# A change to a kernel

A Trainium2 kernel in Tile for eight cores. Each change is traced through the code before it is run; then its result is given, and at the end why.

## The inputs

From the reference program:

~~~python
kernel_name = 'mk_conv_preact_d2_conv_nhwc768_r2_1bedc6'
~~~

The reference program's inputs, by name, type and shape, before any split over the cores:

~~~text
x: bfloat16 [2, 48, 48, 384]
L0_conv_registers: bfloat16 [16, 384]
L0_conv_qkv_w: bfloat16 [1152, 384]
L0_conv_qkv_b: bfloat16 [1152]
L0_conv_out_w: bfloat16 [384, 384]
L0_conv_out_b: bfloat16 [384]
L1_conv_router_w: bfloat16 [4, 384]
L1_conv_router_b: bfloat16 [4]
L1_conv_fc1_w: bfloat16 [4, 96, 384]
L1_conv_fc1_b: bfloat16 [4, 96]
L1_conv_fc2_w: bfloat16 [4, 384, 96]
L1_conv_fc2_b: bfloat16 [4, 384]
~~~

## The kernel

This version passes the check below.

~~~python
import numpy as np
from concourse import mybir, bass
from concourse.libnrt import get_dma_mask_from_physical, PhysicalAddress, logical_to_physical_core_id
BF = mybir.dt.bfloat16
F32 = mybir.dt.float32
ACT = mybir.ActivationFunctionType
ALU = mybir.AluOpType
AX = mybir.AxisListType
POOL = mybir.EngineType.Pool
NPB = mybir.dt.np(BF)
NEG = -1.0e30
G = [list(range(8))]
SCALE = 1.0 / float(np.sqrt(np.float32(32.0)))
KS = [0, 7, 14, 21, 28, 35, 41]
SN = [126] * 5 + [108, 126]
HALF = [[(0, 0, 10), (1, 4, 17), (2, 11, 24), (3, 18, 24)],
        [(3, 24, 31), (4, 25, 38), (5, 32, 44), (6, 38, 48)]]
def input_shard_spec():
    return {"x": ("core_a", ("core_b", "hbm"), None, None)}
def _clip(v, lo, hi):
    return max(lo, min(hi, v))
def _consts():
    bfc = np.zeros((128, 606), np.float32)
    bfc[:, 0:128] = np.eye(128)
    for j in range(4):
        for kc in range(7):
            for kr in range(18):
                bfc[32 * j + kr, 128 + kc * 18 + kr] = 1
                bfc[32 * j + 18 + kc, 128 + kc * 18 + kr] = 1
    r = np.arange(128)
    bfc[0:96, 510:606] = np.eye(96)
    bfc[96, 510:606] = 1
    bfc[:, 254:382] = ((r[:, None] % 64) // 16 == r[None, :] // 32)
    bfc[:, 382:510] = (r[:, None] // 32 == np.arange(128)[None, :] % 64 // 16)
    fc = np.zeros((128, 144), np.float32)
    fc[:, 0:128] = (r[:, None] // 4 == r[None, :] // 4) / (2304.0 * 12)
    for a in range(4):
        fc[:, 128 + 4 * a:128 + 4 * a + a] = -1e-37
    mr = np.zeros((4, 128, 1008), np.float32)
    for p in range(4):
        A = np.full((18, 12), NEG)
        for q in range(12):
            s = _clip(12 * p + q - 3, 0, 41)
            for kr in range(18):
                if kr < 12:
                    R = 12 * p + kr
                elif kr < 15:
                    R = 12 * p + 12 + kr - 12 if p < 3 else -1
                else:
                    R = 12 * p - 3 + kr - 15 if p > 0 else -1
                if s <= R < s + 7:
                    A[kr, q] = 0
        col = 0
        for half in HALF:
            for t, a, b in half:
                for qc in range(a, b):
                    s = _clip(qc - 3, 0, 41)
                    for j in range(4):
                        mr[p, 32 * j:32 * j + 18, col:col + 12] = A
                        for i in range(7):
                            ok = s <= KS[t] + i < s + 7
                            mr[p, 32 * j + 18 + i, col:col + 12] = 0 if ok else NEG
                    col += 12
        assert col == 1008
    return bfc.astype(NPB), fc, mr.astype(NPB)
def _target(arm, r):
    node = arm.node_id_4
    ph = logical_to_physical_core_id(arm.logical - arm.logical % 8 + r, node)
    return ph, PhysicalAddress.from_phys(ph, node_id=node)
def kernel(tc, ins, outs):
    nc = tc.nc
    out = outs[0]
    xf = ins["x"][:].rearrange("b h w c -> (b h w) c")
    of = out[:].rearrange("b h w c -> (b h w) c")
    bfc_np, fc_np, mr_np = _consts()
    bfc_d = nc.inline_tensor(bfc_np, name="bfc_d")
    fc_d = nc.inline_tensor(fc_np, name="fc_d")
    mr_d = nc.inline_tensor(mr_np, name="mr_d")
    V, A, P, T, S = nc.vector, nc.scalar, nc.gpsimd, nc.tensor, nc.sync
    ET = mybir.EngineType
    with (
        tc.sbuf_pool(name="cst", bufs=1) as cst,
        tc.sbuf_pool(name="wk", bufs=1) as wk,
        tc.sbuf_pool(name="rot", bufs=2) as rot,
        tc.psum_pool(name="ps", bufs=2) as pp,
    ):
        def psS():
            return pp.tile([128, 2, 512], F32, name="pS", tag="s", bufs=2)
        def psM():
            return pp.tile([128, 512], F32, name="pM", tag="mm", bufs=2)
        def psO(tag):
            return pp.tile([128, 512], F32, name="p" + tag, tag=tag, bufs=1)
        def wide(p):
            return p[:].rearrange("p a b -> p (a b)").bitcast(BF)
        bfc = cst.tile([128, 606], BF, name="bfc")
        wn = cst.tile([128, 9, 384], BF, name="wn")
        xt = cst.tile([97, 6, 384], BF, name="xt")
        xh = cst.tile([96, 4, 384], BF, name="xh")
        brow = cst.tile([12, 128], BF, name="brow")
        rg = cst.tile([16, 384], BF, name="rg")
        fc = cst.tile([128, 144], F32, name="fc")
        mr = cst.tile([128, 1008], BF, name="mr")
        won = cst.tile([128, 3, 384], BF, name="won")
        f1n = cst.tile([128, 3, 384], BF, name="f1n")
        f2n = cst.tile([128, 3, 4, 96], BF, name="f2n")
        rw = cst.tile([4, 384], BF, name="rw")
        rb = cst.tile([1, 4], BF, name="rb")
        rb6 = cst.tile([1, 6, 4], BF, name="rb6")
        obp = cst.tile([128, 3], BF, name="obp")
        f2x = cst.tile([128, 384], BF, name="f2x")
        qw = ins["L0_conv_qkv_w"][:].rearrange("(t p) c -> p t c", p=128)
        S.dma_start(out=xt[0:96, :, :], in_=xf.rearrange("(i p) c -> p i c", p=96))
        A.preload_act_table_set("natural_log_exp_and_others")
        A.dma_start(out=bfc[:], in_=bfc_d[:])
        A.dma_start(out=wn[:, 0:2, :], in_=qw[:, 0:2, :])
        A.dma_start(out=wn[:, 2:4, :], in_=qw[:, 2:4, :])
        pid = S.partition_id()
        p4 = pid % 4
        P.dma_start(out=brow[0:9, :], in_=ins["L0_conv_qkv_b"][:].rearrange("(t p) -> t p", p=128))
        P.dma_start(out=rg[:], in_=ins["L0_conv_registers"][:])
        P.dma_start(out=fc[:], in_=fc_d[:])
        f2p = cst.tile([128, 3, 3, 128], BF, name="f2p")
        def perm_f2(ct):
            P.tensor_copy(f2p[:, ct].rearrange("p m (e r) -> p e m r", r=32), f2n[:, ct].rearrange("p e (m r) -> p e m r", r=32))
        ident = bfc[:, 0:128]
        maskL = bfc[:, 128:254]
        regm = bfc[:, 254:382]
        krm = bfc[:, 382:510]
        ident1 = bfc[0:97, 510:606]
        ones = cst.tile([128, 512], BF, name="ones")
        V.memset(ones[:], 1.0)
        half_ = cst.tile([128, 1], F32, name="mhalf")
        V.memset(half_[:], -0.5)
        def p3(ap, ct):
            return ap.rearrange("p (a t) -> p a t", t=3)[:, :, ct]
        xT = cst.tile([128, 3, 48, 18], BF, name="xT")
        bT = cst.tile([128, 9], F32, name="bT")
        b1 = cst.tile([128, 3], F32, name="b1")
        wT = cst.tile([128, 3, 1152], BF, name="wT")
        regT = cst.tile([128, 3, 16], BF, name="regT")
        woT = cst.tile([128, 3, 384], BF, name="woT")
        f1T = cst.tile([128, 3, 384], BF, name="f1T")
        f2T = cst.tile([128, 3, 384], BF, name="f2T")
        rwT = cst.tile([128, 3, 4], BF, name="rwT")
        kreg = cst.tile([128, 3, 128], BF, name="kreg")
        reg8 = cst.tile([128, 3, 8, 16], BF, name="reg8")
        vreg = cst.tile([128, 3, 128], BF, name="vreg")
        xn = cst.tile([128, 3, 48, 18], BF, name="xn")
        QT = cst.tile([128, 3, 576], BF, name="QT")
        KT = cst.tile([128, 3, 864], BF, name="KT")
        Vt = cst.tile([128, 7, 384], BF, name="Vt")
        OT = cst.tile([128, 3, 12, 48], BF, name="OT")
        x1 = cst.tile([128, 3, 12, 48], F32, name="x1")
        st1 = wk.tile([128, 3, 2], F32, name="st1")
        xsq = wk.tile([96, 6, 384], BF, name="xsq")
        st2 = wk.tile([128, 6, 2], F32, name="st2")
        racc = wk.tile([128, 288], F32, name="racc")
        P.memset(racc[:], 0.0)
        sqj = wk.tile([128, 288], BF, name="sqj")
        sqj2 = wk.tile([128, 288], BF, name="sqj2")
        b2 = wk.tile([128, 3], F32, name="b2")
        b2r = wk.tile([97, 384], BF, name="b2r")
        b2b = wk.tile([128, 3], BF, name="b2b")
        vb = wk.tile([128, 3], BF, name="vb")
        kcut = [0, 28, 48]
        ev1 = wk.tile([128, 8, 6], F32, name="ev1")
        halo = tc.collective(replica_groups=G, shared_outs=[xh[:], ev1[:]], sems=2)
        cc1 = halo.__enter__()
        for arm in tc.SwitchCoreId([POOL], n=256):
            me = arm.logical % 8
            my = int(arm) % 128
            nxt, prv = me // 4 * 4 + (me + 1) % 4, me // 4 * 4 + (me + 3) % 4
            tot = 0
            for to, j, k in ((nxt, 0, 4), (prv, 2, 0)):
                ph, pa = _target(arm, to)
                cc1.remote_dma(xh[:, j:j + 2], xt[0:96, k:k + 2], remote_sem=cc1.sems[0], pid=pa.pnc, routing_id=pa.rid, dma_engine_mask=get_dma_mask_from_physical(my, ph))
                tot += bin(get_dma_mask_from_physical(ph, my)).count("1")
            cc1.wait_inc(cc1.sems[0], tot, acquire=[xh[:]])
        order = tc.manual_schedule(engines={ET.PE, ET.DVE, ET.Activation, ET.Pool})
        def warm(n):
            pw = psO("o")
            for _ in range(n):
                T.matmul(pw[:], lhsT=ones[:, 0:128], rhs=ones[:], start=True, stop=True)
        def gn_send(st, tagn):
            n = 3 if tagn == "1" else 6
            ev = wk.tile([128, 8, 2 * n], F32, name="ev" + tagn)
            with tc.collective(replica_groups=G, shared_outs=[ev[:]], sems=1) as cc:
                (s,) = cc.sems
                inc = cc.remote_dma_broadcast_einops(ev[:], st[:].rearrange("p a b -> p (a b)"), remote_sem=s, repeat="R p f -> S p R f")
                cc.wait_inc(s, inc, acquire=[ev[:]])
            return ev
        def gn_finish(ev, tagn, gp):
            sm = wk.tile([128, 2], F32, name="sm" + tagn)
            V.tensor_reduce(sm[:], ev[:, bass.ds(b4, 4), :].rearrange("p r (c s) -> p s r c", s=2), axis=AX.XY, op=ALU.add)
            T.matmul(gp[:, 0:2], lhsT=fc[:, 0:128], rhs=sm[:], start=True, stop=True)
            sq = wk.tile([128, 1], F32, name="sq" + tagn)
            g2 = wk.tile([128, 1], F32, name="g2" + tagn)
            va = wk.tile([128, 1], F32, name="va" + tagn)
            rs = wk.tile([128, 1], F32, name="rs" + tagn)
            yield g2, rs
            if tagn == "1":
                V.tensor_scalar(g2[:], gp[:, 0:1], -1.0, None, op0=ALU.mult)
                V.tensor_tensor(sq[:], g2[:], g2[:], op=ALU.mult)
            else:
                A.activation(sq[:], gp[:, 0:1], ACT.Square)
            V.scalar_tensor_tensor(va[:], gp[:, 1:2], 1e-5, sq[:], op0=ALU.add, op1=ALU.subtract)
            if tagn != "1":
                V.tensor_scalar(g2[:], gp[:, 0:1], -1.0, None, op0=ALU.mult)
            P.tensor_tensor(rs[:], va[:], half_[:], op=ALU.pow)
            yield
        def wtrans(dst, src, eng):
            for ct in range(3):
                pm = psM()[:].bitcast(BF)
                for t in range(3):
                    T.transpose(pm[:, 128 * t:128 * t + 128], src(t, ct), ident)
                eng(dst[:, ct, :], pm[:, 0:384])
        with order:
            vp = V.partition_id()
            b4 = V.snap((vp // 4) * 4)
            def late_loads():
                P.tensor_copy(wn[0:1, 6:9, 0:1], st1[0:1, :, 0:1])
                S.dma_start(out=wn[:, 6:9, :], in_=qw[:, 6:9, :])
                for dst in (won[0:1, 0, 0:1], mr[0:1, 0:1], f1n[0:1, 0, 0:1]):
                    P.tensor_copy(dst, st1[0:1, 0, 0:1])
                P.tensor_copy(f2n[0:1, :, 0, 0:1], st1[0:1, :, 0:1])
                S.dma_start(out=mr[:], in_=mr_d[bass.ds(p4, 1), :, :].rearrange("o p c -> (o p) c"))
                S.dma_start(out=won[:], in_=ins["L0_conv_out_w"][:].rearrange("(t p) c -> p t c", p=128))
                S.dma_start(out=f1n[:], in_=ins["L1_conv_fc1_w"][:].rearrange("e h c -> (e h) c").rearrange("(t p) c -> p t c", p=128))
                for ct in range(3):
                    S.dma_start(out=f2n[:, ct], in_=ins["L1_conv_fc2_w"][:, 128 * ct:128 * ct + 128, :].rearrange("e p h -> p e h"))
                S.dma_start(out=obp[:], in_=ins["L0_conv_out_b"][:].rearrange("(p t) -> p t", t=3))
                S.dma_start(out=brow[9:12, :].rearrange("m (e r) -> m e r", r=32), in_=ins["L1_conv_fc1_b"][:].rearrange("e (m r) -> m e r", r=32))
                S.dma_start(out=rw[:], in_=ins["L1_conv_router_w"][:])
                P.memset(f2x[:], 0.0)
                S.dma_start(out=f2x[:].rearrange("(e r) c -> e r c", r=32)[:, 0, :], in_=ins["L1_conv_fc2_b"][:])
                S.dma_start(out=rb[:], in_=ins["L1_conv_router_b"][:].rearrange("(o e) -> o e", o=1))
            warm(6)
            V.tensor_copy(wn[0:1, 4:6, 0:1], xt[0:1, 0:2, 0:1])
            S.dma_start(out=wn[:, 4:6, :], in_=qw[:, 4:6, :])
            A.activation(xsq[:, 0:3], xt[0:96, 0:3], ACT.Square)
            V.tensor_tensor(xsq[:, 3:6], xt[0:96, 3:6], xt[0:96, 3:6], op=ALU.mult)
            sums = psO("d")
            for ct in range(3):
                for i in range(6):
                    T.matmul(sums[:, 2 * ct:2 * ct + 1], lhsT=p3(xt[0:96, i, :], ct), rhs=ones[0:96, 0:1], start=i == 0, stop=i == 5)
            warm(2)
            for ct in range(3):
                for i in (3, 4, 5, 0, 1, 2):
                    T.matmul(sums[:, 2 * ct + 1:2 * ct + 2], lhsT=p3(xsq[:, i, :], ct), rhs=ones[0:96, 0:1], start=i == 3, stop=i == 2)
            V.tensor_copy(st1[:].rearrange("p a b -> p (a b)"), sums[:, 0:6])
            cc1.remote_dma_broadcast_einops(ev1[:], st1[:].rearrange("p a b -> p (a b)"), remote_sem=cc1.sems[1], repeat="R p f -> S p R f")
            cc1.wait_inc(cc1.sems[1], 16, acquire=[ev1[:]])
            halo.__exit__(None, None, None)
            late_loads()
            px = [wide(psS()), wide(psS()), psO("o")[:].bitcast(BF)]
            for ct in range(3):
                for i in range(6):
                    T.transpose(px[ct][:, 96 * i:96 * i + 96], p3(xt[0:96, i, :], ct), ident[0:96, 0:96])
                (V.tensor_copy if ct == 1 else A.copy)(xT[:, ct, :, 0:12].rearrange("p k r -> p r k"), px[ct][:, 0:576].rearrange("p (r k) -> p r k", k=48))
            def wqk(ct, eng):
                pm = psM()[:].bitcast(BF)
                for t in range(4):
                    T.transpose(pm[:, 128 * t:128 * t + 128], p3(wn[:, t, :], ct), ident)
                eng(wT[:, ct, 0:512], pm[:, 0:512])
            def halo_t(ct, eng):
                for i, c0, q0, q1 in ((0, 672, 0, 96), (2, 576, 0, 96), (3, 672, 0, 48), (1, 768, 0, 96)):
                    T.transpose(px[ct][:, c0:c0 + q1 - q0], p3(xh[q0:q1, i, :], ct), ident[q0:q1, q0:q1])
                eng(xT[:, ct, :, 12:18].rearrange("p k r -> p r k"), px[ct][:, 576:864].rearrange("p (r k) -> p r k", k=48))
            wqk(0, V.tensor_copy)
            wqk(1, A.copy)
            halo_t(0, A.copy)
            gq = gn_finish(ev1, "1", sums[:, 16:18])
            g2, rs = next(gq)
            next(gq)
            halo_t(1, V.tensor_copy)
            halo_t(2, A.copy)
            wqk(2, V.tensor_copy)
            pm = psM()[:].bitcast(BF)
            T.transpose(pm[:, 0:9], brow[0:9, :], ident[0:9, 0:9])
            for c in range(3):
                T.transpose(pm[:, 16 + 16 * c:32 + 16 * c], p3(rg[:], c), ident[0:16, 0:16])
            V.tensor_copy(bT[:], pm[:, 0:9])
            A.copy(regT[:].rearrange("p a b -> p (a b)"), pm[:, 16:64])
            p45 = psM()[:].bitcast(BF)
            for c in range(3):
                for t in range(4, 6):
                    c0 = 256 * c + 128 * (t - 4)
                    T.transpose(p45[:, c0:c0 + 128], p3(wn[:, t, :], c), ident)
            A.copy(wT[:, :, 512:768], p45[:, 0:768].rearrange("p (c n) -> p c n", c=3))
            V.tensor_scalar(xn[:, :, 0:28, :], xT[:, :, 0:28, :], g2[:, 0:1], rs[:, 0:1], op0=ALU.add, op1=ALU.mult)
            P.tensor_scalar(xn[:, :, 28:48, :], xT[:, :, 28:48, :], g2[:, 0:1], rs[:, 0:1], op0=ALU.add, op1=ALU.mult)
            P.tensor_copy(reg8[:], regT[:].unsqueeze(2).to_broadcast([128, 3, 8, 16]))
            P.tensor_copy(vb[:], bT[:, 6:9])
            for ct in range(3):
                perm_f2(ct)
            P.tensor_copy(rb6[:], rb[:].unsqueeze(1).to_broadcast([1, 6, 4]))
            pk = psO("d")
            def reg_k():
                for g in range(3):
                    for ct in range(3):
                        T.matmul(pk[:, 16 * g:16 * g + 16], lhsT=wT[:, ct, 384 + 128 * g:512 + 128 * g], rhs=regT[:, ct, :], start=ct == 0, stop=ct == 2)
            def wv_t():
                px = wide(psS())
                for ct in range(3):
                    for t in range(6, 9):
                        c0 = 384 * ct + 128 * (t - 6)
                        T.transpose(px[:, c0:c0 + 128], p3(wn[:, t, :], ct), ident)
                A.copy(wT[:, :, 768:1152], px[:, 0:1152].rearrange("p (c n) -> p c n", c=3))
            def wo_t():
                for ct in range(3):
                    pm = psM()[:].bitcast(BF)
                    for t in range(3):
                        T.transpose(pm[:, 128 * t:128 * t + 128], won[:, t, 128 * ct:128 * ct + 128], ident)
                    V.tensor_copy(woT[:, ct, :], pm[:, 0:384])
            def kreg_evac():
                for g in range(3):
                    V.scalar_tensor_tensor(kreg[:, g, :].rearrange("p (a b) -> p a b", b=16), pk[:, 16 * g:16 * g + 16].unsqueeze(1).to_broadcast([128, 8, 16]), bT[:, 3 + g:4 + g], krm.rearrange("p (a b) -> p a b", b=16), op0=ALU.add, op1=ALU.mult)
            warm(2)
            def early_f():
                fo, fd = psO("o")[:].bitcast(BF), psO("d")[:].bitcast(BF)
                for ct in range(3):
                    for t in range(3):
                        c0 = 384 * (ct % 2) + 128 * t
                        T.transpose((fo if ct < 2 else fd)[:, c0:c0 + 128], p3(f1n[:, t, :], ct), ident)
                for t in range(3):
                    T.transpose(fd[:, 384 + 128 * t:512 + 128 * t], f2p[:, t, 0], ident)
                for ct in range(2):
                    A.copy(f1T[:, ct, :].rearrange("p (m e r) -> p m e r", e=4, r=32), fo[:, 384 * ct:384 * ct + 384].rearrange("p (e m r) -> p m e r", e=4, r=32))
                A.copy(f1T[:, 2, :].rearrange("p (m e r) -> p m e r", e=4, r=32), fd[:, 0:384].rearrange("p (e m r) -> p m e r", e=4, r=32))
                A.copy(f2T[:, 0, :], fd[:, 384:768])
            def late_regs():
                pm = psM()
                for ct in range(3):
                    T.matmul(pm[:, 0:384], lhsT=reg8[:, ct].rearrange("p a b -> p (a b)"), rhs=wT[:, ct, 768:1152], start=ct == 0, stop=ct == 2)
                V.tensor_tensor(vreg[:], pm[:, 0:384].rearrange("p (a b) -> p a b", b=128), regm.unsqueeze(1).to_broadcast([128, 3, 128]), op=ALU.mult)
            def late_f(which, ct):
                pm = psM()[:].bitcast(BF)
                for t in range(3):
                    T.transpose(pm[:, 128 * t:128 * t + 128], p3(f1n[:, t, :], ct) if which == 1 else f2p[:, t, ct], ident)
                if which == 1:
                    V.tensor_copy(f1T[:, ct, :].rearrange("p (m e r) -> p e m r", e=4, r=32), pm[:, 0:384].rearrange("p (e m r) -> p e m r", e=4, r=32))
                else:
                    V.tensor_copy(f2T[:, ct, :], pm[:, 0:384])
            units = [(g, h) for h in range(2) for g in range(3)]
            pts, prs = {}, {}
            def proj_qk(g, h):
                pm = psM()
                for ct in range(3):
                    T.matmul(pm[:, 0:288], lhsT=wT[:, ct, 128 * g:128 * g + 128], rhs=xn[:, ct, 24 * h:24 * h + 24, 0:12], start=ct == 0, stop=ct == 2)
                V.tensor_scalar(QT[:, g, 288 * h:288 * h + 288], pm[:, 0:288], bT[:, g:g + 1], None, op0=ALU.add)
                k0, k1 = kcut[h], kcut[h + 1]
                n = (k1 - k0) * 18
                pm = psM()
                for ct in range(3):
                    T.matmul(pm[:, 0:n], lhsT=wT[:, ct, 384 + 128 * g:512 + 128 * g], rhs=xn[:, ct, k0:k1, :], start=ct == 0, stop=ct == 2)
                V.tensor_scalar(KT[:, g, k0 * 18:k1 * 18], pm[:, 0:n], bT[:, 3 + g:4 + g], None, op0=ALU.add)
            def proj_v(t):
                n = SN[t]
                pm = psM()
                for ct in range(3):
                    T.matmul(pm[0:n, 0:384], lhsT=xn[:, ct].rearrange("p k r -> p (k r)")[:, 18 * KS[t]:18 * KS[t] + n], rhs=wT[:, ct, 768:1152], start=ct == 0, stop=ct == 2)
                V.tensor_copy(Vt[0:n, t, :], pm[0:n, 0:384])
            def scores(g, h, mid=None):
                pm = psO("d")
                T.matmul(pm[:, 0:288], lhsT=kreg[:, g, :], rhs=QT[:, g, 288 * h:288 * h + 288], start=True, stop=True)
                pr_ = rot.tile([128, 288], BF, name="preg", tag="preg", bufs=2)
                A.activation(pr_[:], pm[:, 0:288], ACT.Exp, scale=SCALE)
                prs[g, h] = pr_
                pair = [psS(), psS()]
                pts[g, h] = []
                for j in range(4):
                    q = slice(32 * j, 32 * j + 32)
                    T.matmul(pair[j // 2][0:126, j % 2, 0:504], lhsT=maskL[q, :], rhs=mr[q, 504 * h:504 * h + 504], start=True, stop=False, skip_group_check=True)
                col = 0
                for t, a, b in HALF[h]:
                    n = 12 * (b - a)
                    for j in range(4):
                        q = slice(32 * j, 32 * j + 32)
                        T.matmul(pair[j // 2][0:SN[t], j % 2, col:col + n], lhsT=KT[q, g, 18 * KS[t]:18 * KS[t] + SN[t]], rhs=QT[q, g, 12 * a:12 * b], start=False, stop=True, skip_group_check=True)
                    col += n
                for pr in range(2):
                    pt = rot.tile([128, 2, 504], BF, name="pt", tag="pt", bufs=5)
                    A.activation(pt[0:126], pair[pr][0:126, :, 0:504], ACT.Exp, scale=SCALE)
                    pts[g, h].append(pt)
                    if pr == 0 and mid is not None:
                        mid()
            def pv(g, h):
                o, d = psO("o"), psO("d")
                pt, prg = pts[g, h], prs[g, h]
                for dst, isd in ((d, True), (o, False)):
                    col = 0
                    for si, (t, a, b) in enumerate(HALF[h]):
                        n = 12 * (b - a)
                        q0 = 12 * (a - 24 * h)
                        for j in range(4):
                            q = slice(32 * j, 32 * j + 32)
                            hd = 32 * (4 * g + j)
                            lhs = ones[0:SN[t], 0:32] if isd else Vt[0:SN[t], t, hd:hd + 32]
                            T.matmul(dst[q, q0:q0 + n], lhsT=lhs, rhs=pt[j // 2][0:SN[t], j % 2, col:col + n], start=si == 0, stop=False, skip_group_check=True)
                        col += n
                T.matmul(d[:, 0:288], lhsT=regm[64:128, :], rhs=prg[64:128], start=False, stop=True, skip_group_check=True)
                T.matmul(o[:, 0:288], lhsT=vreg[0:64, g, :], rhs=prg[0:64], start=False, stop=True, skip_group_check=True)
                return o, d
            def norm(g, h, od):
                o, d = od
                ld = rot.tile([128, 288], F32, name="ld", tag="ld", bufs=2)
                A.activation(ld[:], d[:, 0:288], ACT.Ln)
                rc = rot.tile([128, 288], F32, name="rc", tag="rc", bufs=2)
                A.activation(rc[:], ld[:], ACT.Exp, scale=-1.0)
                P.tensor_tensor(racc[:], racc[:], rc[:], op=ALU.add)
                V.tensor_tensor(OT[:, g, :, 24 * h:24 * h + 24].rearrange("p r k -> p k r"), o[:, 0:288].rearrange("p (k r) -> p k r", r=12), rc[:].rearrange("p (k r) -> p k r", r=12), op=ALU.mult)
            po_banks = {}
            def out_close(h, cts):
                for ct in cts:
                    pm = po_banks[h][ct]
                    V.tensor_scalar(x1[:, ct, :, 24 * h:24 * h + 24], pm.rearrange("p (r k) -> p r k", k=24), b2[:, ct:ct + 1], None, op0=ALU.add, op1=ALU.add, accum_out=sth[:, h, ct:ct + 1])
                    A.activation(sqj[:], pm, ACT.Square, bias=b2[:, ct:ct + 1], accum_out=sqh[:, h, ct:ct + 1])
            proj_qk(0, 0)
            reg_k()
            kreg_evac()
            wv_t()
            scores(0, 0)
            proj_qk(1, 0)
            proj_v(0)
            proj_v(1)
            scores(1, 0)
            proj_v(2)
            proj_v(3)
            late_regs()
            proj_qk(2, 0)
            od = pv(0, 0)
            late_f(2, 1)
            norm(0, 0, od)
            scores(2, 0)
            early_f()
            proj_qk(0, 1)
            proj_v(4)
            od = pv(1, 0)
            late_f(2, 2)
            norm(1, 0, od)
            scores(0, 1)
            wo_t()
            proj_qk(1, 1)
            proj_v(5)
            od = pv(2, 0)
            proj_v(6)
            pm = psM()
            for ct in range(3):
                for g in range(3):
                    T.matmul(pm[:, ct:ct + 1], lhsT=p3(woT[:, g, :], ct), rhs=vb[:, g:g + 1], start=g == 0, stop=g == 2)
            V.tensor_tensor(b2[:], pm[:, 0:3], obp[:], op=ALU.add)
            V.tensor_copy(b2b[:], b2[:])
            norm(2, 0, od)
            scores(1, 1)
            proj_qk(2, 1)
            od = pv(0, 1)
            pm = psM()
            for ct in range(3):
                T.matmul(pm[96:97, 128 * ct:128 * ct + 128], lhsT=b2b[:, ct:ct + 1], rhs=ident, start=True, stop=True, tile_position=(0, 96))
            V.tensor_copy(b2r[96:97, :].rearrange("p (a t) -> p t a", t=3), pm[96:97, 0:384].rearrange("p (t a) -> p t a", t=3))
            P.tensor_copy(xt[96:97, 0:6, :], b2r[96:97, :].unsqueeze(1).to_broadcast([1, 6, 384]))
            for ct in range(3):
                pm = psM()
                po_banks[0] = {ct: pm[:, 0:288]}
                for g in range(3):
                    T.matmul(pm[:, 0:288], lhsT=p3(woT[:, g, :], ct), rhs=OT[:, g, :, 0:24], start=g == 0, stop=g == 2)
                xr = x1[:, ct, :, 0:24]
                V.scalar_tensor_tensor(xr, pm[:, 0:288].rearrange("p (r k) -> p r k", k=24), b2[:, ct:ct + 1], xT[:, ct, 0:24, 0:12].rearrange("p k r -> p r k"), op0=ALU.add, op1=ALU.add, accum_out=st2[:, ct, 0:1])
            norm(0, 1, od)
            scores(2, 1, mid=lambda: norm(1, 1, pv(1, 1)))
            for ct in range(3):
                V.scalar_tensor_tensor(sqj[:].rearrange("p (r k) -> p r k", k=24), x1[:, ct, :, 0:24], 1.0, x1[:, ct, :, 0:24], op0=ALU.mult, op1=ALU.mult, accum_out=st2[:, ct, 1:2])
            bank = {}
            def po(i):
                return bank[i][0:96, 0:384]
            def pre_a(i):
                T.matmul(po(i), lhsT=ident1, rhs=xt[:, i, :], start=True, stop=False)
            def pre_b(i, gs):
                for g in gs:
                    T.matmul(po(i), lhsT=OT[:, g].rearrange("p r k -> p (r k)")[:, 96 * i:96 * i + 96], rhs=woT[:, g, :], start=False, stop=False)
            def out_x(ct):
                T.matmul(pb[ct], lhsT=ident, rhs=xT[:, ct, 24:48, 0:12].rearrange("p k r -> p r k"), start=True, stop=False)
            def out_g(ct, gs):
                for g in gs:
                    T.matmul(pb[ct], lhsT=p3(woT[:, g, :], ct), rhs=OT[:, g, :, 24:48], start=False, stop=g == 2)
            pb = [psM()[:, 0:288], psM()[:, 0:288], None]
            w1 = psS()
            bank[0], bank[1] = w1[:, 0], w1[:, 1]
            for ct in (0, 1):
                out_x(ct)
                out_g(ct, [0])
            for i in (0, 1):
                pre_a(i)
                pre_b(i, [0])
            for ct in (0, 1):
                out_g(ct, [1])
            od = pv(2, 1)
            norm(2, 1, od)
            w2 = psS()
            pb[2] = w2[:, 0, 0:288]
            bank[2], bank[3] = w2[:, 1], w2[:, 0]
            out_x(2)
            out_g(2, [0, 1])
            for i in (0, 1):
                pre_b(i, [1])
            pre_a(2)
            pre_b(2, [0, 1])
            for ct in range(3):
                out_g(ct, [2])
            def x1_evac(ct):
                V.tensor_scalar(x1[:, ct, :, 24:48], pb[ct].rearrange("p (r k) -> p r k", k=24), b2[:, ct:ct + 1], None, op0=ALU.add, op1=ALU.add, accum_out=st2[:, 3 + ct, 0:1])
            def x1_sq(ct):
                A.activation(sqj2[:], pb[ct], ACT.Square, bias=b2[:, ct:ct + 1], accum_out=st2[:, 3 + ct, 1:2])
            x1_evac(0)
            x1_sq(1)
            A.activation(x1[:, 1, :, 24:48], pb[1].rearrange("p (r k) -> p r k", k=24), ACT.Identity, bias=b2[:, 1:2], accum_out=st2[:, 4, 0:1])
            x1_sq(0)
            x1_evac(2)
            V.scalar_tensor_tensor(sqj[:].rearrange("p (r k) -> p r k", k=24), x1[:, 2, :, 24:48], 1.0, x1[:, 2, :, 24:48], op0=ALU.mult, op1=ALU.mult, accum_out=st2[:, 5, 1:2])
            A.preload_act_table_set("gelu_and_others")
            ev2 = gn_send(st2, "2")
            for i in (0, 1, 2):
                pre_b(i, [2])
            pm = psM()[:].bitcast(BF)
            for ct in range(3):
                T.transpose(pm[:, 4 * ct:4 * ct + 4], p3(rw[:], ct), ident[0:4, 0:4])
            T.transpose(pm[:, 16:28], brow[0:12, :], ident[0:12, 0:12])
            V.tensor_copy(rwT[:].rearrange("p a b -> p (a b)"), pm[:, 0:12])
            V.tensor_copy(b1[:], pm[:, 25:28])
            bank[4] = psO("o")
            for i in (4,):
                pre_a(i)
                pre_b(i, [0, 1, 2])
            lg = psO("d")
            def warmd(n):
                for _ in range(n):
                    T.matmul(lg[:, 0:512], lhsT=ones[:, 0:128], rhs=ones[:], start=True, stop=True, skip_group_check=True)
            warmd(2)
            gq = gn_finish(ev2, "2", psM())
            g22, rs2 = next(gq)
            next(gq)
            pre_a(3)
            pre_b(3, [0, 1, 2])
            warmd(2)
            T.matmul(lg[0:96, 0:24], lhsT=ones[0:1, 0:96], rhs=rb6[:].rearrange("p a b -> p (a b)"), start=True, stop=False, skip_group_check=True)
            xn2 = cst.tile([128, 3, 576], BF, name="xn2")
            x1f = x1[:].rearrange("p c r k -> p c (r k)")
            nb = wk.tile([128, 1], F32, name="nb")
            P.tensor_tensor(nb[:], g22[:], rs2[:], op=ALU.mult)
            for k in range(2):
                cs = slice(192 * k, 192 * k + 192)
                V.tensor_scalar(xn2[:, :, cs], x1f[:, :, cs], g22[:, 0:1], rs2[:, 0:1], op0=ALU.add, op1=ALU.mult)
            A.activation(xn2[:, :, 384:576], x1f[:, :, 384:576], ACT.Identity, bias=nb[:], scale=rs2[:])
            for i in range(6):
                for ct in range(3):
                    T.matmul(lg[0:96, 4 * i:4 * i + 4], lhsT=xn2[:, ct, 96 * i:96 * i + 96], rhs=rwT[:, ct, :], start=False, stop=ct == 2, skip_group_check=True)
            l3 = lg[0:96, 0:24].rearrange("p (a b) -> p a b", b=4)
            B44 = [96, 6, 4, 4]
            mx = wk.tile([96, 6], F32, name="mx")
            V.tensor_reduce(mx[:], l3, axis=AX.X, op=ALU.max)
            l3s = wk.tile([96, 6, 4], F32, name="l3s")
            V.tensor_copy(l3s[:], l3)
            Ls = wk.tile([96, 6, 4], F32, name="Ls")
            V.tensor_tensor(Ls[:], l3, mx[:].unsqueeze(2).to_broadcast([96, 6, 4]), op=ALU.subtract)
            df = wk.tile(B44, F32, name="df")
            V.tensor_tensor(df[:], l3s[:].unsqueeze(2).to_broadcast(B44), l3s[:].unsqueeze(3).to_broadcast(B44), op=ALU.subtract)
            th = wk.tile([96, 6, 4], F32, name="th")
            A.activation(th[:], Ls[:], ACT.Tanh, scale=0.5)
            gt = wk.tile(B44, F32, name="gt")
            V.tensor_tensor(gt[:], df[:], fc[0:96, 128:144].rearrange("p (a b) -> p a b", b=4).unsqueeze(1).to_broadcast(B44), op=ALU.is_gt)
            rk = wk.tile([96, 6, 4], F32, name="rk")
            V.tensor_reduce(rk[:], gt[:], axis=AX.X, op=ALU.add)
            om = wk.tile([96, 6, 4], F32, name="om")
            V.tensor_scalar(om[:], th[:], -1.0, 1.0, op0=ALU.mult, op1=ALU.add)
            sp = wk.tile([96, 6, 4], F32, name="sp")
            V.tensor_scalar(sp[:], rk[:], 1.5, 1e-8, op0=ALU.is_lt, op1=ALU.add)
            orc = wk.tile([96, 6, 4], F32, name="orc")
            V.reciprocal(orc[:], om[:])
            E = wk.tile([96, 6, 4], F32, name="E")
            V.scalar_tensor_tensor(E[:], th[:], 1.0, orc[:], op0=ALU.add, op1=ALU.mult)
            ep = wk.tile([96, 6, 4], F32, name="ep")
            V.tensor_tensor(ep[:], sp[:], E[:], op=ALU.mult)
            es = wk.tile([96, 6, 4], F32, name="es")
            V.scalar_tensor_tensor(es[:], rk[:], 1.5, E[:], op0=ALU.is_lt, op1=ALU.mult)
            den = wk.tile([96, 6], F32, name="den")
            V.tensor_reduce(den[:], ep[:], axis=AX.X, op=ALU.add)
            rden = wk.tile([96, 6], F32, name="rden")
            V.reciprocal(rden[:], den[:])
            cbw = wk.tile([96, 6, 4, 32], BF, name="cbw")
            hid = cst.tile([128, 3, 576], BF, name="hid")
            hw = cst.tile([128, 3, 576], BF, name="hw")
            ws = cst.tile([128, 576], BF, name="ws")
            def fc1(k, ms):
                cs = slice(288 * k, 288 * k + 288)
                for m in ms:
                    pm = psM()
                    for ct in range(3):
                        T.matmul(pm[:, 0:288], lhsT=f1T[:, ct, 128 * m:128 * m + 128], rhs=xn2[:, ct, cs], start=ct == 0, stop=ct == 2)
                    A.activation(hid[:, m, cs], pm[:, 0:288], ACT.Gelu, bias=b1[:, m:m + 1])
            CH = [(i, i + 1) for i in range(6)]
            NCH = len(CH)
            recv = [wk.tile([96, 8, b - a, 384], BF, name=f"recv{k}") for k, (a, b) in enumerate(CH)]
            def wexp(i0, i1):
                if i1 == i0 + 1:
                    V.tensor_scalar(cbw[:, i0], es[:, i0, :].unsqueeze(2).to_broadcast([96, 4, 32]), rden[:, i0:i1], None, op0=ALU.mult)
                else:
                    sh = [96, i1 - i0, 4, 32]
                    V.tensor_tensor(cbw[:, i0:i1], es[:, i0:i1, :].unsqueeze(3).to_broadcast(sh), rden[:, i0:i1].unsqueeze(2).unsqueeze(3).to_broadcast(sh), op=ALU.mult)
            wps = {}
            def wmm(i0, i1):
                pm = psM()
                for i in range(i0, i1):
                    wps[i] = pm[:, 96 * (i - i0):96 * (i - i0) + 96]
                    T.matmul(wps[i], lhsT=cbw[:, i].rearrange("p e r -> p (e r)"), rhs=ident[0:96, 0:96], start=True, stop=True)
                return pm[:, 0:96 * (i1 - i0)]
            def mulp(i):
                cs = slice(96 * i, 96 * i + 96)
                V.tensor_tensor(hw[:, :, cs], hid[:, :, cs], wps[i].unsqueeze(1).to_broadcast([128, 3, 96]), op=ALU.mult)
            def mul(i0, i1):
                cs = slice(96 * i0, 96 * i1)
                V.tensor_tensor(hw[:, :, cs], hid[:, :, cs], ws[:, cs].unsqueeze(1).to_broadcast([128, 3, 96 * (i1 - i0)]), op=ALU.mult)
            def fin(i):
                ts = slice(96 * i, 96 * i + 96)
                for m in range(3):
                    T.matmul(po(i), lhsT=hw[:, m, ts], rhs=f2T[:, m, :], start=False, stop=False)
                T.matmul(po(i), lhsT=ws[:, ts], rhs=f2x[:], start=False, stop=True)
            def evac(i, eng):
                for k, (a, b) in enumerate(CH):
                    if a <= i < b:
                        eng(recv[k][:, 0, i - a, :], po(i))
            fc1(0, [0, 1])
            warmd(2)
            fc1(0, [2])
            warmd(1)
            fc1(1, [0])
            warmd(1)
            fc1(1, [1])
            wexp(0, 1)
            w = wmm(0, 1)
            bank[5] = psO("d")
            pre_a(5)
            pre_b(5, [0, 1, 2])
            wexp(1, 3)
            mulp(0)
            A.copy(ws[:, 0:96], w)
            w = wmm(1, 3)
            V.tensor_copy(ws[:, 96:288], w)
            fin(0)
            evac(0, A.copy)
            mul(1, 3)
            fc1(1, [2])
            wexp(3, 6)
            fin(1)
            evac(1, A.copy)
            w = wmm(3, 6)
            V.tensor_copy(ws[:, 288:576], w)
            fin(2)
            mul(3, 4)
            evac(2, A.copy)
            fin(3)
            mul(4, 6)
            evac(3, V.tensor_copy)
            fin(4)
            evac(4, A.copy)
            fin(5)
            evac(5, V.tensor_copy)
        with tc.collective(replica_groups=G, shared_outs=[r[:, 1:8] for r in recv], sems=NCH) as cc:
            for arm in tc.SwitchCoreId([POOL], n=256):
                me = arm.logical % 8
                my = int(arm) % 128
                if me:
                    ph, pa = _target(arm, 0)
                    mask = get_dma_mask_from_physical(my, ph)
                    for k in range(NCH):
                        cc.remote_dma(recv[k][:, me], recv[k][:, 0], remote_sem=cc.sems[k], pid=pa.pnc, routing_id=pa.rid, dma_engine_mask=mask)
                else:
                    cc.wait_entry_barrier(synchronizes=[])
                    tot = sum(bin(get_dma_mask_from_physical(_target(arm, r)[0], my)).count("1") for r in range(1, 8))
                    for k in range(NCH):
                        cc.wait_inc(cc.sems[k], tot, acquire=[recv[k][:, 1:8]])
        gp_ = nc.partition_id()
        with tc.If(gp_ == 0):
            for k, (a, b) in enumerate(CH):
                for own in ([0, 1] if k == 0 else []):
                    S.dma_start(out=of[96 * own:96 * own + 96, :], in_=recv[own][:, 0, 0])
                for u in range(b - a):
                    def dst(r0, r1):
                        return of.rearrange("(r i p) c -> i p r c", i=6, p=96)[a + u, :, r0:r1, :]
                    S.dma_start(out=dst(1 if k < 2 else 0, 8), in_=recv[k][:, 1 if k < 2 else 0:, u])
~~~

## The check

Each version is built for the chip and then run in the instruction-level simulator with its race detector on. The run must end, and the outputs must be finite and agree with the reference within bounds. A version can fail by a data race, a semaphore race, a deadlock, NaN or inf, wrong values, a read of memory that it has not written, or a refusal by the build. The simulator fills memory that was never written with NaN and refuses most reads of bytes that still belong to an earlier tile. Tile gives a tile its slot at its first write; tiles of one tag take their slots in the order in which the code first writes them, while other ready work may be reordered; a deadlock over slots is found when the kernel is built.

## Change 1, to the kernel above

~~~diff
--- before.py
+++ after.py
@@ -37,6 +37,7 @@
     for a in range(4):
         fc[:, 128 + 4 * a:128 + 4 * a + a] = -1e-37
     mr = np.zeros((4, 128, 1008), np.float32)
+    m01 = np.zeros((4, 126, 1008), np.float32)
     for p in range(4):
         A = np.full((18, 12), NEG)
         for q in range(12):
@@ -60,9 +61,11 @@
                         for i in range(7):
                             ok = s <= KS[t] + i < s + 7
                             mr[p, 32 * j + 18 + i, col:col + 12] = 0 if ok else NEG
+                            if ok:
+                                m01[p, 18 * i:18 * i + 18, col:col + 12] = A == 0
                     col += 12
         assert col == 1008
-    return bfc.astype(NPB), fc, mr.astype(NPB)
+    return bfc.astype(NPB), fc, np.ascontiguousarray(mr[:, :, 504:]).astype(NPB), m01.astype(NPB)
 def _target(arm, r):
     node = arm.node_id_4
     ph = logical_to_physical_core_id(arm.logical - arm.logical % 8 + r, node)
@@ -72,9 +75,10 @@
     out = outs[0]
     xf = ins["x"][:].rearrange("b h w c -> (b h w) c")
     of = out[:].rearrange("b h w c -> (b h w) c")
-    bfc_np, fc_np, mr_np = _consts()
+    bfc_np, fc_np, mr_np, m01_np = _consts()
     bfc_d = nc.inline_tensor(bfc_np, name="bfc_d")
     fc_d = nc.inline_tensor(fc_np, name="fc_d")
+    m01_d = nc.inline_tensor(m01_np, name="m01_d")
     mr_d = nc.inline_tensor(mr_np, name="mr_d")
     V, A, P, T, S = nc.vector, nc.scalar, nc.gpsimd, nc.tensor, nc.sync
     ET = mybir.EngineType
@@ -99,7 +103,8 @@
         brow = cst.tile([12, 128], BF, name="brow")
         rg = cst.tile([16, 384], BF, name="rg")
         fc = cst.tile([128, 144], F32, name="fc")
-        mr = cst.tile([128, 1008], BF, name="mr")
+        mr = cst.tile([128, 504], BF, name="mr")
+        m01 = cst.tile([126, 1008], BF, name="m01")
         won = cst.tile([128, 3, 384], BF, name="won")
         f1n = cst.tile([128, 3, 384], BF, name="f1n")
         f2n = cst.tile([128, 3, 4, 96], BF, name="f2n")
@@ -220,14 +225,15 @@
             def late_loads():
                 P.tensor_copy(wn[0:1, 6:9, 0:1], st1[0:1, :, 0:1])
                 S.dma_start(out=wn[:, 6:9, :], in_=qw[:, 6:9, :])
-                for dst in (won[0:1, 0, 0:1], mr[0:1, 0:1], f1n[0:1, 0, 0:1]):
+                for dst in (m01[0:1, 0:1], won[0:1, 0, 0:1], mr[0:1, 0:1], f1n[0:1, 0, 0:1]):
                     P.tensor_copy(dst, st1[0:1, 0, 0:1])
                 P.tensor_copy(f2n[0:1, :, 0, 0:1], st1[0:1, :, 0:1])
-                S.dma_start(out=mr[:], in_=mr_d[bass.ds(p4, 1), :, :].rearrange("o p c -> (o p) c"))
+                S.dma_start(out=m01[:], in_=m01_d[bass.ds(p4, 1), :, :].rearrange("o p c -> (o p) c"))
                 S.dma_start(out=won[:], in_=ins["L0_conv_out_w"][:].rearrange("(t p) c -> p t c", p=128))
                 S.dma_start(out=f1n[:], in_=ins["L1_conv_fc1_w"][:].rearrange("e h c -> (e h) c").rearrange("(t p) c -> p t c", p=128))
                 for ct in range(3):
                     S.dma_start(out=f2n[:, ct], in_=ins["L1_conv_fc2_w"][:, 128 * ct:128 * ct + 128, :].rearrange("e p h -> p e h"))
+                S.dma_start(out=mr[:], in_=mr_d[bass.ds(p4, 1), :, :].rearrange("o p c -> (o p) c"))
                 S.dma_start(out=obp[:], in_=ins["L0_conv_out_b"][:].rearrange("(p t) -> p t", t=3))
                 S.dma_start(out=brow[9:12, :].rearrange("m (e r) -> m e r", r=32), in_=ins["L1_conv_fc1_b"][:].rearrange("e (m r) -> m e r", r=32))
                 S.dma_start(out=rw[:], in_=ins["L1_conv_router_w"][:])
@@ -300,12 +306,11 @@
                     for ct in range(3):
                         T.matmul(pk[:, 16 * g:16 * g + 16], lhsT=wT[:, ct, 384 + 128 * g:512 + 128 * g], rhs=regT[:, ct, :], start=ct == 0, stop=ct == 2)
             def wv_t():
-                px = wide(psS())
                 for ct in range(3):
-                    for t in range(6, 9):
-                        c0 = 384 * ct + 128 * (t - 6)
-                        T.transpose(px[:, c0:c0 + 128], p3(wn[:, t, :], ct), ident)
-                A.copy(wT[:, :, 768:1152], px[:, 0:1152].rearrange("p (c n) -> p c n", c=3))
+                    pm = psM()[:].bitcast(BF)
+                    for t in range(3):
+                        T.transpose(pm[:, 128 * t:128 * t + 128], p3(wn[:, 6 + t, :], ct), ident)
+                    V.tensor_copy(wT[:, ct, 768:1152], pm[:, 0:384])
             def wo_t():
                 for ct in range(3):
                     pm = psM()[:].bitcast(BF)
@@ -317,17 +322,13 @@
                     V.scalar_tensor_tensor(kreg[:, g, :].rearrange("p (a b) -> p a b", b=16), pk[:, 16 * g:16 * g + 16].unsqueeze(1).to_broadcast([128, 8, 16]), bT[:, 3 + g:4 + g], krm.rearrange("p (a b) -> p a b", b=16), op0=ALU.add, op1=ALU.mult)
             warm(2)
             def early_f():
-                fo, fd = psO("o")[:].bitcast(BF), psO("d")[:].bitcast(BF)
-                for ct in range(3):
+                fo = psO("o")[:].bitcast(BF)
+                for ct in range(2):
                     for t in range(3):
-                        c0 = 384 * (ct % 2) + 128 * t
-                        T.transpose((fo if ct < 2 else fd)[:, c0:c0 + 128], p3(f1n[:, t, :], ct), ident)
-                for t in range(3):
-                    T.transpose(fd[:, 384 + 128 * t:512 + 128 * t], f2p[:, t, 0], ident)
+                        c0 = 384 * ct + 128 * t
+                        T.transpose(fo[:, c0:c0 + 128], p3(f1n[:, t, :], ct), ident)
                 for ct in range(2):
                     A.copy(f1T[:, ct, :].rearrange("p (m e r) -> p m e r", e=4, r=32), fo[:, 384 * ct:384 * ct + 384].rearrange("p (e m r) -> p m e r", e=4, r=32))
-                A.copy(f1T[:, 2, :].rearrange("p (m e r) -> p m e r", e=4, r=32), fd[:, 0:384].rearrange("p (e m r) -> p m e r", e=4, r=32))
-                A.copy(f2T[:, 0, :], fd[:, 384:768])
             def late_regs():
                 pm = psM()
                 for ct in range(3):
@@ -343,7 +344,7 @@
                     V.tensor_copy(f2T[:, ct, :], pm[:, 0:384])
             units = [(g, h) for h in range(2) for g in range(3)]
             pts, prs = {}, {}
-            def proj_qk(g, h):
+            def proj_qk(g, h, kact=False):
                 pm = psM()
                 for ct in range(3):
                     T.matmul(pm[:, 0:288], lhsT=wT[:, ct, 128 * g:128 * g + 128], rhs=xn[:, ct, 24 * h:24 * h + 24, 0:12], start=ct == 0, stop=ct == 2)
@@ -353,7 +354,10 @@
                 pm = psM()
                 for ct in range(3):
                     T.matmul(pm[:, 0:n], lhsT=wT[:, ct, 384 + 128 * g:512 + 128 * g], rhs=xn[:, ct, k0:k1, :], start=ct == 0, stop=ct == 2)
-                V.tensor_scalar(KT[:, g, k0 * 18:k1 * 18], pm[:, 0:n], bT[:, 3 + g:4 + g], None, op0=ALU.add)
+                if kact:
+                    A.activation(KT[:, g, k0 * 18:k1 * 18], pm[:, 0:n], ACT.Identity, bias=bT[:, 3 + g:4 + g])
+                else:
+                    V.tensor_scalar(KT[:, g, k0 * 18:k1 * 18], pm[:, 0:n], bT[:, 3 + g:4 + g], None, op0=ALU.add)
             def proj_v(t):
                 n = SN[t]
                 pm = psM()
@@ -368,22 +372,29 @@
                 prs[g, h] = pr_
                 pair = [psS(), psS()]
                 pts[g, h] = []
-                for j in range(4):
-                    q = slice(32 * j, 32 * j + 32)
-                    T.matmul(pair[j // 2][0:126, j % 2, 0:504], lhsT=maskL[q, :], rhs=mr[q, 504 * h:504 * h + 504], start=True, stop=False, skip_group_check=True)
+                if mid is not None:
+                    for j in range(4):
+                        q = slice(32 * j, 32 * j + 32)
+                        T.matmul(pair[j // 2][0:126, j % 2, 0:504], lhsT=maskL[q, :], rhs=mr[q, :], start=True, stop=False, skip_group_check=True)
                 col = 0
                 for t, a, b in HALF[h]:
                     n = 12 * (b - a)
                     for j in range(4):
                         q = slice(32 * j, 32 * j + 32)
-                        T.matmul(pair[j // 2][0:SN[t], j % 2, col:col + n], lhsT=KT[q, g, 18 * KS[t]:18 * KS[t] + SN[t]], rhs=QT[q, g, 12 * a:12 * b], start=False, stop=True, skip_group_check=True)
+                        T.matmul(pair[j // 2][0:SN[t], j % 2, col:col + n], lhsT=KT[q, g, 18 * KS[t]:18 * KS[t] + SN[t]], rhs=QT[q, g, 12 * a:12 * b], start=mid is None, stop=True, skip_group_check=True)
                     col += n
                 for pr in range(2):
-                    pt = rot.tile([128, 2, 504], BF, name="pt", tag="pt", bufs=5)
+                    pt = rot.tile([128, 2, 504], BF, name="pt", tag="pt", bufs=6)
                     A.activation(pt[0:126], pair[pr][0:126, :, 0:504], ACT.Exp, scale=SCALE)
                     pts[g, h].append(pt)
-                    if pr == 0 and mid is not None:
-                        mid()
+                    if pr == 0:
+                        if mid is not None:
+                            mid()
+                        else:
+                            maskmul(P, g, h, 0)
+            def maskmul(eng, g, h, pr):
+                pt = pts[g, h][pr]
+                eng.tensor_tensor(pt[0:126], pt[0:126], m01[:, 504 * h:504 * h + 504].unsqueeze(1).to_broadcast([126, 2, 504]), op=ALU.mult)
             def pv(g, h):
                 o, d = psO("o"), psO("d")
                 pt, prg = pts[g, h], prs[g, h]
@@ -415,35 +426,41 @@
                     pm = po_banks[h][ct]
                     V.tensor_scalar(x1[:, ct, :, 24 * h:24 * h + 24], pm.rearrange("p (r k) -> p r k", k=24), b2[:, ct:ct + 1], None, op0=ALU.add, op1=ALU.add, accum_out=sth[:, h, ct:ct + 1])
                     A.activation(sqj[:], pm, ACT.Square, bias=b2[:, ct:ct + 1], accum_out=sqh[:, h, ct:ct + 1])
-            proj_qk(0, 0)
+            proj_qk(0, 0, kact=True)
             reg_k()
             kreg_evac()
             wv_t()
             scores(0, 0)
             proj_qk(1, 0)
             proj_v(0)
+            early_f()
             proj_v(1)
+            maskmul(V, 0, 0, 1)
             scores(1, 0)
+            proj_qk(2, 0)
             proj_v(2)
             proj_v(3)
+            maskmul(V, 1, 0, 1)
             late_regs()
-            proj_qk(2, 0)
             od = pv(0, 0)
-            late_f(2, 1)
+            late_f(1, 2)
             norm(0, 0, od)
             scores(2, 0)
-            early_f()
             proj_qk(0, 1)
             proj_v(4)
+            maskmul(V, 2, 0, 1)
             od = pv(1, 0)
-            late_f(2, 2)
+            late_f(2, 0)
             norm(1, 0, od)
             scores(0, 1)
             wo_t()
             proj_qk(1, 1)
             proj_v(5)
+            maskmul(V, 0, 1, 1)
             od = pv(2, 0)
             proj_v(6)
+            late_f(2, 1)
+            late_f(2, 2)
             pm = psM()
             for ct in range(3):
                 for g in range(3):
@@ -453,6 +470,7 @@
             norm(2, 0, od)
             scores(1, 1)
             proj_qk(2, 1)
+            maskmul(V, 1, 1, 1)
             od = pv(0, 1)
             pm = psM()
             for ct in range(3):
~~~

### Trace

1. Hunks in diff order.
   - `_consts` adds `m01` [4,126,1008] and returns `mr[:, :, 504:]` only.
   - `kernel` unpacks four constants and adds `m01_d`. SBUF tile `mr` shrinks to [128,504], and `m01` [126,1008] is new.
   - `late_loads` adds a marker write and a DMA for `m01`, and moves the `mr` DMA later.
   - `wv_t` uses three `psM` tiles (tag mm) instead of one `psS` tile (tag s).
   - `early_f` keeps only the "o" bank and f1T for ct 0 and 1.
   - `proj_qk` gains `kact`, which evacuates KT on ScalarE.
   - `scores` issues the mask matmul only with `mid`. Otherwise the QK matmuls carry `start=True`, tag pt has 6 slots, and `maskmul` multiplies by `m01`.
   - The main sequence moves `early_f`, `proj_qk(2, 0)` and the `late_f` calls, and adds `maskmul(V, ...)`.

2. Constants. Is the slice for `mr` the right half? Half 0 has n = 120+156+156+72 = 504 columns, so columns 504 onward are half 1. The only remaining reader is `rhs=mr[q, :]` under `mid is not None`, that is `scores(2, 1, ...)`, h=1. The columns match. In `m01`, `m01[p, 18 * i:18 * i + 18, col:col + 12] = A == 0` gives an (18,12) block for i = 0..6, rows 0..125. This fits.

3. Loads. `m01` gets a one-element Pool write and then the DMA `S.dma_start(out=m01[:], ...)`, and both precede any `maskmul` in the code. `mr` likewise is marked and loaded before `scores(2, 1)`. The DRAM slice [1,126,1008] matches the tile [126,1008]. Closed.

4. Space. `mr` loses 1008 bytes, `m01` adds 2016, and a sixth pt slot adds 2016: about 3 KB per partition. The largest tiles are the six `recv` (36,864 bytes), then some dozens of tiles of 2 to 7 KB, roughly 150 KB in all against about 208 KB usable. PSUM tags are unchanged: s 4 banks, mm 2, o 1, d 1. Closed.

5. `wv_t`. Per ct, `pm[:, 128 * t:128 * t + 128]` for t = 0..2 writes columns 0..383, and `V.tensor_copy(wT[:, ct, 768:1152], pm[:, 0:384])` reads the same. Readers are `proj_v` and `late_regs`, both later. The three mm tiles rotate over two slots, each freed by its own VectorE copy. Closed.

6. `early_f` and `late_f`. Is every part of f1T and f2T still written? f1T ct 0 and 1 come from `early_f`, and ct 2 from `late_f(1, 2)`. f2T comes from `late_f(2, 0)`, `late_f(2, 1)` and `late_f(2, 2)`. All precede `fc1` and `fin`. Slot order for "o": the `warm(2)` tile, then `fo`, then `pv(0, 0)`. `fo` is released by two ScalarE copies queued after the exps of `scores(0, 0)`; those exps wait only for earlier PE work. `f1n` is a DMA that waits on no later work. Closed.

7. `kact`. `A.activation(KT..., ACT.Identity, bias=bT[:, 3 + g:4 + g])` reads PSUM and writes SBUF bf16, with a [128,1] bias, and adds the same bias as before. `bT` was written by VectorE earlier. Closed.

8. pt slots. Do six slots deadlock? Units (0,0), (1,0) and (2,0) take six. `scores(0, 1)` needs the slots of (0,0), read last by `pv(0, 0)`, issued earlier. `scores(1, 1)` needs those of (1,0), freed by `pv(1, 0)`. `scores(2, 1)` needs those of (2,0), freed by `pv(2, 0)`. Its `mid` reads (1,1), which occupies other slots. No cycle.

9. `maskmul`. Is every non-mid pair multiplied before its `pv`? pr 0 goes on Pool inside `scores`. pr 1 goes on VectorE for (0,0), (1,0), (2,0), (0,1) and (1,1), each before the matching `pv`. The function is defined after `scores` but before the first call. Operands are SBUF only, so Pool touches no PSUM. Both inputs start at partition 0, so the VectorE cross-quadrant case does not arise. The output is in place at identical positions. Columns `504 * h:504 * h + 504` match. Closed.

10. `start=mid is None` on the QK matmuls. Four segments share a bank with disjoint columns, each `start=True`. The Trainium skill's PSUM page says such a matmul clears bits of the whole bank in the quadrants it writes, but not the data. Each segment receives just one matmul, so nothing accumulates and earlier segments keep their scores. No loss there.

11. Coverage of the bank that the exp reads: `A.activation(pt[0:126], pair[pr][0:126, :, 0:504], ACT.Exp, ...)`. Which matmuls write all 126 rows? In the old code the mask matmul wrote `[0:126, j % 2, 0:504]` first. Now only the QK matmuls write `[0:SN[t], j % 2, col:col + n]`.
    - Half 0 uses t = 0..3, SN = 126 each, columns 0..503: full coverage for `scores(0, 0)`, `(1, 0)` and `(2, 0)`.
    - Half 1: t=3 covers columns 0..83 with 126 rows, t=4 84..239 with 126 rows, t=5 240..383 with SN[5] = 108 rows, t=6 384..503 with 126 rows.
    - So in `scores(0, 1)` rows 108..125 of columns 240..383 receive no write in this `pS` tile, in all four j banks.

12. Does anything else fill those 18 rows? The same PSUM page says inactive partitions of a written quadrant keep their data and only the bit is set. The tile is a fresh `psS()`; `mr` no longer reaches it because `mid` is None; no memset exists. The bytes there were last written for an earlier tile of tag s, for instance the scores of an earlier unit. `pv` reads only `pt[j // 2][0:SN[t], ...]`, 108 rows for t=5, so the final values would not depend on these rows. But the ScalarE read itself covers them, and the check refuses a read of bytes that still belong to an earlier tile. Nothing in the printed lines narrows the read.

13. Remaining places. `scores(1, 1)` has the same hole. `scores(2, 1)` still has the mask matmul over 126 rows and `start=False` for QK, so it is whole. `proj_qk(2, 0)` moved earlier reads only `wT` and `xn`, already written. mm tiles still rotate in code order, each with its evacuation right after.

14. Weighing. Constants, loads, space, slots and the mask products hold. The one fault, certain on every schedule, is first met at `scores(0, 1)`: the exp over `pair[pr][0:126, :, 0:504]` takes rows 108..125 of columns 240..383, which only the removed mask matmul wrote. The forecast is a refusal of that read as another tile's leftover data, not wrong values, since those rows are never consumed by `pv`.

Verdict before the run: it reads memory that it has not written, or goes out of bounds (chance of passing: 5 in 100).

### Result

The version read memory that it had not written, or went out of bounds.

~~~text
concourse.bass_interp.WorkerFailure: Worker process crashed during simulation: 1 (exit code 1), 2 (exit code 1), 3 (exit code 1), 4 (exit code 1), 5 (exit code 1), 6 (exit code 1), 7 (exit code 1), 8 (exit code 1)
Worker 1 raised RuntimeError: Attempt to read data for psum tensor pS_1401 (id: 48) accessed memory that's potentially conflicting with
- pS_1311 (line 92, id: 39)
(The other workers' errors are in this exception's `raised`, and on stderr.)
~~~

## Trying a fix

Steps 11 and 12 found it: the message's pS_1401 is the `psS()` tile under the exp, and pS_1311 (line 92, id 39) an earlier holder of its bytes. `SN[5]` leaves 18 rows stale. The score matmul must write all 126 rows itself.

~~~diff
--- before.py
+++ after.py
@@ -382,5 +382,5 @@
                     for j in range(4):
                         q = slice(32 * j, 32 * j + 32)
-                        T.matmul(pair[j // 2][0:SN[t], j % 2, col:col + n], lhsT=KT[q, g, 18 * KS[t]:18 * KS[t] + SN[t]], rhs=QT[q, g, 12 * a:12 * b], start=mid is None, stop=True, skip_group_check=True)
+                        T.matmul(pair[j // 2][0:126, j % 2, col:col + n], lhsT=KT[q, g, 18 * KS[t]:18 * KS[t] + 126], rhs=QT[q, g, 12 * a:12 * b], start=mid is None, stop=True, skip_group_check=True)
                     col += n
                 for pr in range(2):
~~~

For t=5 the key columns become 630..755, inside KT's 864 and already written by `proj_qk(g, 1)`, so both `scores(0, 1)` and `scores(1, 1)` cover rows 0..125 in every column read. The 18 extra rows hold finite scores, and `pv` still takes only 108, so key column 41 is not counted twice. Instruction count, tiles and slots stay the same. A remaining risk is a later fault hidden by this stop, in the moved calls or the mask product. Chance of passing: 88 in 100.

The patched version passed the check.

The run confirms that writing the third half-1 segment over all 126 rows removes the refusal and that the other changed lines pass with it; the patched version was not run on a chip. It cures the stale read, adds no ordering and keeps the whole change. "The score matmul must write all 126 rows itself" is too strong: an exp narrowed per segment would also avoid the read, provided `maskmul` were narrowed too.

## Why change 1 failed

The deciding rule is the check's own: it refuses most reads of bytes that still belong to an earlier tile, whether or not the value is used later. Before the change, the mask matmul wrote `[0:126, j % 2, 0:504]` in every unit, so the shorter QK write for t=5 left nothing stale.

On a chip (not run) the leftover rows are exponentiated and masked, but `pv` takes only `[0:SN[t]]`, 108 rows there, so by the code only the checker objects.

The trace in hindsight. Steps 11 and 12 decided it: the row count of t=5 against the 126 rows that the exp reads, and the absence of any other writer. Step 4 is false in "The largest tiles are the six `recv`": each is 8·384·2 = 6,144 bytes, while `wT`, `wn` and `x1` are 6,912 each; the total of 36,864 and the conclusion stand. Step 13's "`scores(1, 1)` has the same hole" is right by the code, and the same edited line fills it in the patched version. Step 13 is inexact twice, without effect: `proj_qk(2, 0)` also reads `bT` in its evacuations, written long before, and not every mm tile is evacuated right after, since `pb[0]` and `pb[1]` are held past `pv(2, 1)`, in lines that the change does not touch. The conclusions of steps 5 to 10 agree with the passing run, since the patched version differs from the failing one only in the QK line.

To carry over. When a full-tile initialising matmul is dropped and partial writes take over `start=True`, compare the rows and columns each partial write covers, segment by segment, with the extent the later engine reads, even where the consumer discards the surplus.
